# A change to a kernel

A Trainium2 kernel in Tile for eight cores. Each change is traced through the code before it is run; then its result is given, and at the end why.

## The inputs

From the reference program:

~~~python
kernel_name = 'mk_adj_ffn_d1_adj_r2_d6138a'
_drawn_inputs = setup_float32
def setup_float32(seed: int=0):
    np.random.seed(seed)
    _w = jnp.asarray
    def _rec_inputs():
        import jax
        import jax.numpy as jnp
        _gk = jax.random.key(0)
        x = -0.0005207 + 1.001 * jax.random.normal(jax.random.fold_in(_gk, 1), (4096, 128), jnp.float32)
        _w = (1.0 + jnp.arange(4096, dtype=jnp.float32)) ** (-0.5)
        _w = _w / _w.mean()
        _pij = jnp.clip(0.000976562 * _w[:, None] * _w[None, :], 0.0, 1.0)
        _a = jax.random.uniform(jax.random.fold_in(_gk, 2), (4096, 4096)) < _pij
        _a = jnp.logical_or(_a, jnp.swapaxes(_a, -1, -2))
        _a = jnp.logical_or(_a, jnp.eye(4096, dtype=bool))
        _af = _a.astype(jnp.float32)
        _af = _af * jax.random.uniform(jax.random.fold_in(_gk, 3), (4096, 4096), jnp.float32, 0.05, 2.05)
        adj = _af
        return (x, adj)
    x, adj = _rec_inputs()
    def _L0_gnn_setup():
        import jax, jax.numpy as jnp
        import numpy as np
        N = 4096
        D = 128
        CUTOFF = 1.0
        MU = 1.0
        SIGMA = 0.5
        def sensitivity(r, mu, sigma):
            return jnp.exp(-(1.0 / r - 1.0 / mu) ** 2 / (2.0 * sigma * sigma))
        key = jax.random.key(0)
        k_z, k_d, k_w = jax.random.split(key, 3)
        z = jax.random.normal(k_z, (N, D), dtype=jnp.float32)
        dist_matrix = jax.random.uniform(k_d, (N, N), dtype=jnp.float32) * 2.0 + 0.05
        W = jax.random.normal(k_w, (D, D), dtype=jnp.float32)
        B = jnp.zeros((D,), dtype=jnp.float32)
        return {'z': z, 'dist_matrix': dist_matrix, 'W': W, 'B': B}
    _L0_gnn_all = _L0_gnn_setup()
    _L0_gnn_in = {k: v for k, v in _L0_gnn_all.items() if k in ('W', 'B')}
    del _L0_gnn_all
    def _L0_ffn_setup():
        import jax, jax.numpy as jnp
        import numpy as np
        N_EXPERTS = 8
        TOP_K = 2
        key = jax.random.key(0)
        ks = jax.random.split(key, 5)
        B, T, C, E, H = (8, 1024, 128, 8, 341)
        scale = 1.0 / np.sqrt(C)
        return {'x': jax.random.normal(ks[0], (B, T, C), dtype=jnp.float32), 'router_w': jax.random.normal(ks[1], (E, C), dtype=jnp.float32) * scale, 'w1': jax.random.normal(ks[2], (E, H, C), dtype=jnp.float32) * scale, 'w2': jax.random.normal(ks[3], (E, C, H), dtype=jnp.float32) * (1.0 / np.sqrt(H)), 'w3': jax.random.normal(ks[4], (E, H, C), dtype=jnp.float32) * scale}
    _L0_ffn_all = _L0_ffn_setup()
    _L0_ffn_in = {k: v for k, v in _L0_ffn_all.items() if k in ('router_w', 'w1', 'w2', 'w3')}
    del _L0_ffn_all
    return {'x': x, 'adj': adj, 'L0_gnn_W': _L0_gnn_in['W'], 'L0_gnn_B': _L0_gnn_in['B'], 'L0_ffn_router_w': _L0_ffn_in['router_w'], 'L0_ffn_w1': _L0_ffn_in['w1'], 'L0_ffn_w2': _L0_ffn_in['w2'], 'L0_ffn_w3': _L0_ffn_in['w3']}
def setup_float32(seed=0):
    import zlib
    import numpy as np
    out = dict(_drawn_inputs(seed))
    spreads = {'L0_gnn_B': (0.0, 0.418)}
    factors = {}
    for name, (base, spread) in spreads.items():
        noise = np.random.default_rng([zlib.crc32(name.encode()), seed]).standard_normal(out[name].shape)
        drawn = base * np.exp(spread * noise) if base else spread * noise
        out[name] = jnp.asarray(drawn.astype(out[name].dtype))
    for name, factor in factors.items():
        out[name] = (out[name] * factor).astype(out[name].dtype)
    return out
def setup_inputs():
    return {k: jnp.asarray(v).astype(jnp.bfloat16) for k, v in setup_float32(0).items()}
~~~

## The kernel

This version passes the check below.

~~~python
import math
import concourse.bass as bass
from concourse import mybir
from concourse.kernels.custom_comms.operand import DstId, remote_transfer
from concourse.libnrt import PhysicalAddress, get_dma_mask_from_physical, logical_to_physical_core_id
from concourse.masks import make_identity
A = mybir.ActivationFunctionType
O = mybir.AluOpType
X = mybir.AxisListType.X
BF = mybir.dt.bfloat16
F16 = mybir.dt.float16
F32 = mybir.dt.float32
I16 = mybir.dt.int16
EG = mybir.EngineType
PSUM = bass.MemoryType.PSUM
GROUPS = [list(range(8))]
E, H, C = 8, 341, 128
HC = (128, 128, 85)
WSLOT = 2 * H + 3 * C
B0 = 1.0 / 18.03125
SUM = 8.5
LO_BITS = float(0x3D80)
BIG = 1152.0
BELOW1 = 1.0 - 2.0**-9
PE_SUM = (0, 1, 2)
SIGN = {0: 0, 1: 0, 2: 0, 5: 1024}
RT2 = math.sqrt(2.0)
GC = math.sqrt(math.pi) / 2
UNITS = [
    (0, 0, 512),
    (0, 512, 512),
    (0, 1024, 1024),
    (0, 2048, 2048),
    (1, 0, 2048),
    (1, 2048, 2048),
    (2, 0, 2048),
    (2, 2048, 2048),
    (3, 0, 2048),
    (3, 2048, 1024),
    (3, 3072, 1024),
]
NU = len(UNITS)
def input_shard_spec():
    m = ("core_a", "core_b", "hbm")
    return {
        "adj": (m, None),
        "x": (m, None),
        "L0_ffn_w1": (m, None, None),
        "L0_ffn_w2": (m, None, None),
        "L0_ffn_w3": (m, None, None),
    }
def kernel(tc, ins, outs):
    nc = tc.nc
    x, adj = ins["x"], ins["adj"]
    out = outs[0]
    V, S, G, T = nc.vector, nc.scalar, nc.gpsimd, nc.tensor
    with (
        tc.sbuf_pool(name="const", bufs=1) as cp,
        tc.sbuf_pool(name="adj", bufs=6) as ap,
        tc.sbuf_pool(name="work", bufs=3) as wp,
        tc.sbuf_pool(name="small", bufs=2) as sp,
        tc.tile_pool(name="psum", bufs=1, space=PSUM) as pp,
        tc.tile_pool(name="dram", bufs=1, space=bass.MemoryType.DRAM) as dp,
    ):
        def bank(nm, tag="t"):
            return pp.tile([128, 512], F32, name=nm, tag=tag, bufs={"t": 5, "acc": 2, "misc": 1}[tag])
        man = tc.manual_schedule(engines={EG.PE, EG.Activation, EG.DVE, EG.Pool})
        man.__enter__()
        xt = cp.tile([128, 4, C], BF, name="xt")
        adj4 = adj[:, :].rearrange("(p b) j -> b p j", b=4)
        rt = {}
        def load(u):
            b, c0, n = UNITS[u]
            rt[u] = ap.tile([128, n], BF, name=f"r{u}", tag="r")
            nc.sync.dma_start(out=rt[u][:], in_=adj4[b, :, c0 : c0 + n])
        load(0)
        nc.sync.dma_start(out=xt[:], in_=x[:, :].rearrange("(b p) f -> p b f", p=128))
        wg = cp.tile([128, C], BF, name="wg")
        S.dma_start(out=wg[:], in_=ins["L0_gnn_W"][:, :])
        bg = cp.tile([128, C], BF, name="bg")
        S.dma_start(out=bg[:], in_=ins["L0_gnn_B"][:].unsqueeze(0).to_broadcast([128, C]))
        w1 = cp.tile([128, 3, C], BF, name="w1")
        w3 = cp.tile([128, 3, C], BF, name="w3")
        w2 = cp.tile([128, H], BF, name="w2")
        rw = cp.tile([8, C], BF, name="rw")
        for u in range(1, 5):
            load(u)
        for wt, nm in ((w1, "L0_ffn_w1"), (w3, "L0_ffn_w3")):
            nc.sync.dma_start(out=wt[:, 0:2, :], in_=ins[nm][0, 0:256, :].rearrange("(k p) c -> p k c", p=128))
            nc.sync.dma_start(out=wt[0:85, 2, :], in_=ins[nm][0, 256:341, :])
        nc.sync.dma_start(out=w2[:], in_=ins["L0_ffn_w2"][0, :, :])
        nc.sync.dma_start(out=rw[:], in_=ins["L0_ffn_router_w"][:, :])
        load(5)
        xr = cp.tile([128, 4, C], BF, name="xr")
        nc.sync.dma_start(out=xr[:], in_=x[:, :].rearrange("(p b) f -> p b f", b=4))
        for u in range(6, NU):
            load(u)
        ident = cp.tile([128, 128], BF, name="ident")
        make_identity(nc, ident[:])
        identf = cp.tile([128, 128], F16, name="identf")
        G.tensor_copy(identf[:], ident[:])
        cen = cp.tile([128, 128], BF, name="cen")
        V.tensor_scalar(out=cen[:], in0=ident[:], scalar1=-1.0 / C, scalar2=None, op0=O.add)
        zeros = cp.tile([128, 512], BF, name="zeros")
        V.memset(zeros[:], 0.0)
        sumt = cp.tile([128, 1], F32, name="sumt")
        G.memset(sumt[:], SUM)
        identm = cp.tile([128, 128], BF, name="identm")
        V.tensor_scalar(out=identm[:], in0=ident[:], scalar1=-BIG / 2, scalar2=None, op0=O.mult)
        ident85 = cp.tile([128, 128], BF, name="ident85")
        V.tensor_scalar(out=ident85[:], in0=ident[:], scalar1=SUM, scalar2=None, op0=O.mult)
        mhalf = cp.tile([128, 4], F32, name="mhalf")
        G.memset(mhalf[:], -0.5)
        half = cp.tile([128, 8], F32, name="half")
        G.memset(half[:], 0.5)
        epst = cp.tile([128, 1], F32, name="epst")
        G.memset(epst[:], 1e-5)
        warm = cp.tile([128, 1], F32, name="warm")
        S.activation(warm[:], epst[:], A.Derivative_Erf)
        mine = cp.tile([128, 4, C], BF, name="mine")
        msg = cp.tile([128, 8, 4, C], BF, name="msg")
        wmine = cp.tile([128, WSLOT], BF, name="wmine")
        wall = cp.tile([128, 8, WSLOT], BF, name="wall")
        allo = cp.tile([128, 8, 4, C], BF, name="allo")
        G.memset(wmine[:, 2 * H + 2 * C :], 0.0)
        G.memset(allo[:].rearrange("p r b f -> p (r b f)").bitcast(F32), 0.0)
        ccm = tc.collective(replica_groups=GROUPS, shared_outs=[msg[:], wall[:], allo[:]], sems=4)
        cc = ccm.__enter__()
        mv = cp.tile([128, 4, 2], F32, name="mv")
        ve1 = cp.tile([128, 4], F32, name="ve1")
        rs1 = cp.tile([128, 4], F32, name="rs1")
        wc = cp.tile([128, C], BF, name="wc")
        xtT = cp.tile([128, 512], BF, name="xtT")
        mraw = cp.tile([128, 4, C], BF, name="mraw")
        def message():
            sts = [cp.tile([128, V.BN_STATS_DIM], F32, name=f"st{b}") for b in range(4)]
            for b in range(4):
                V.bn_stats(out=sts[b][:], in_=xt[:, b, :])
            for b in range(4):
                V.bn_aggr(out=mv[:, b, :], in_=sts[b][:])
            G.tensor_scalar(out=ve1[:], in0=mv[:, :, 1], scalar1=1.0, scalar2=1e-5, op0=O.mult, op1=O.add)
            G.tensor_tensor(out=rs1[:], in0=ve1[:], in1=mhalf[:], op=O.pow)
            warm_pe(3)
            wcp = bank("wcp", "misc")
            T.matmul(wcp[:, 0:C], cen[:], wg[:], start=True, stop=True)
            S.copy(wc[:], wcp[:, 0:C])
            xp = bank("xp")
            xpb = xp[:].bitcast(BF)[:, 0:512]
            for b in range(4):
                T.transpose(xpb[:, b * 128 : (b + 1) * 128], xt[:, b, :], ident[:])
            S.copy(xtT[:], xpb)
            warm_pe(2)
            mp = bank("mp")
            for b in range(4):
                T.matmul(mp[:, b * C : (b + 1) * C], xtT[:, b * 128 : (b + 1) * 128], wc[:], start=True, stop=True)
            return mp
        def message_act(mp):
            for b in range(4):
                S.activation(mraw[:, b, :], mp[:, b * C : (b + 1) * C], A.Copy, scale=rs1[:, b : b + 1])
        def message_out():
            V.tensor_tensor(
                out=mine[:], in0=mraw[:], in1=bg[:].unsqueeze(1).to_broadcast([128, 4, C]), op=O.add
            )
        y0s, ts, gs, ms, y1s = {}, {}, {}, {}, {}
        def st_t(u):
            st_y0(u)
            st_t2(u)
        def st_y0(u):
            b, c0, n = UNITS[u]
            r = rt[u]
            y0s[u] = wp.tile([128, n], BF, name=f"y0_{u}", tag="y0")
            V.tensor_scalar(
                out=y0s[u][:].bitcast(I16), in0=r[:].bitcast(I16), scalar1=LO_BITS, scalar2=-1.0, op0=O.max, op1=O.mult
            )
        def st_t2(u):
            b, c0, n = UNITS[u]
            ts[u] = wp.tile([128, n], F16, name=f"t_{u}", tag="t")
            V.tensor_tensor(out=ts[u][:], in0=rt[u][:], in1=y0s[u][:], op=O.mult)
        def warm_pe(k):
            for _ in range(k):
                w = bank("warm")
                T.matmul(w[:], zeros[:, 0:128], zeros[:], start=True, stop=True)
        def psplit(u):
            n = UNITS[u][2]
            return 0 if u == 2 else n if n < 2048 else 1536 if u == 8 else 1152 if u > 4 else 1024
        def st_g(u):
            n = UNITS[u][2]
            h = n // 2
            p = psplit(u)
            y1s[u] = wp.tile([128, n], F16, name=f"y1_{u}", tag="y1", bufs=4)
            if u in PE_SUM:
                gs[u] = ts[u]
                for c in range(p, n, 512):
                    q = slice(c, c + 512)
                    G.tensor_tensor(out=y1s[u][:, q], in0=ts[u][:, q], in1=y0s[u][:, q], op=O.mult)
                return
            gs[u] = wp.tile([128, n], F16, name=f"g_{u}", tag="g")
            h = n if u == NU - 1 else 1152 if 5 <= u <= 8 else h
            if u in (4, NU - 1):
                V.tensor_scalar(out=gs[u][:, 0:h], in0=ts[u][:, 0:h], scalar1=1.0, scalar2=SUM, op0=O.mult, op1=O.add)
            else:
                S.activation(gs[u][:, 0:h], ts[u][:, 0:h], A.Identity, bias=sumt[:])
            if h < n:
                G.tensor_scalar(out=gs[u][:, h:n], in0=ts[u][:, h:n], scalar1=1.0, scalar2=SUM, op0=O.mult, op1=O.add)
            if p < n:
                G.tensor_tensor(out=y1s[u][:, p:n], in0=gs[u][:, p:n], in1=y0s[u][:, p:n], op=O.mult)
        def st_y(u):
            n = UNITS[u][2]
            h = psplit(u)
            if h == 0:
                return
            V.tensor_tensor(out=y1s[u][:, 0:h], in0=gs[u][:, 0:h], in1=y0s[u][:, 0:h], op=O.mult)
        def st_sign(u):
            n = UNITS[u][2]
            ms[u] = wp.tile([128, n], BF, name=f"m_{u}", tag="m", bufs=4)
            k = SIGN.get(u, n)
            if k < n:
                S.activation(ms[u][:, k:], rt[u][:, k:], A.Sign, bias=-BELOW1)
        def st_m(u):
            k = SIGN.get(u, UNITS[u][2])
            if k:
                V.tensor_scalar(
                    out=ms[u][:, 0:k], in0=rt[u][:, 0:k], scalar1=1.0, scalar2=-BIG, op0=O.is_ge, op1=O.mult
                )
        wTs = {}
        def st_T(u, qs=None):
            b, c0, n = UNITS[u]
            for q in range(n // 512) if qs is None else qs:
                sgn = q * 512 >= SIGN.get(u, n)
                tp = bank(f"tp{u}_{q}")
                for j in range(4):
                    s = slice(q * 512 + j * 128, q * 512 + (j + 1) * 128)
                    d = tp[:, j * 128 : (j + 1) * 128]
                    T.matmul(d, y1s[u][:, s], identf[:], start=True, stop=False)
                    if u in PE_SUM:
                        T.matmul(d, y0s[u][:, s], ident85[:], start=False, stop=False)
                    T.matmul(d, ms[u][:, s], identm[:] if sgn else ident[:], start=False, stop=True)
                wT = cp.tile([128, 512], BF, name=f"wT{u}_{q}")
                S.activation(
                    wT[:], tp[:], A.Derivative_Erf, bias=RT2 * (B0 * BIG / 2 - 1.0) if sgn else -RT2, scale=-B0 * RT2
                )
                wTs[b, c0 // 512 + q] = wT
        def st_main(u, qs=None):
            b, c0, n = UNITS[u]
            for q in range(n // 512) if qs is None else qs:
                main(b, c0 // 512 + q)
        accs = {}
        def main(b, k):
            if k == 0:
                accs[b] = bank(f"acc{b}", "acc")
            for j in range(4):
                T.matmul(
                    accs[b][:, 0:C], wTs[b, k][:, j * 128 : (j + 1) * 128], msg[:, k, j, :],
                    start=k == 0 and j == 0, stop=k == 7 and j == 3,
                )
        x2 = cp.tile([128, 4, C], F32, name="x2")
        xn = cp.tile([128, 4, C], BF, name="xn")
        xT = cp.tile([128, 4, 128], BF, name="xT")
        lg = cp.tile([128, 4, 8], F32, name="lg")
        rwT = cp.tile([128, 8], BF, name="rwT")
        mv2, rs2 = {}, {}
        def ln2a_steps(b):
            V.scalar_tensor_tensor(
                out=x2[:, b, :], in0=accs[b][:, 0:C], scalar=GC, in1=xr[:, b, :], op0=O.mult, op1=O.add
            )
            yield
            st = sp.tile([128, V.BN_STATS_DIM], F32, tag="st")
            V.bn_stats(out=st[:], in_=x2[:, b, :])
            yield
            mv2[b] = cp.tile([128, 2], F32, name=f"mv2_{b}")
            V.bn_aggr(out=mv2[b][:], in_=st[:])
            ve = sp.tile([128, 1], F32, tag="ve")
            G.tensor_scalar(out=ve[:], in0=mv2[b][:, 1:2], scalar1=1.0, scalar2=1e-5, op0=O.mult, op1=O.add)
            rs2[b] = cp.tile([128, 1], F32, name=f"rs2_{b}")
            G.tensor_tensor(out=rs2[b][:], in0=ve[:], in1=mhalf[:, 0:1], op=O.pow)
        def ln2a(b):
            for _ in ln2a_steps(b):
                pass
        def ln2b(b):
            V.tensor_scalar(
                out=xn[:, b, :], in0=x2[:, b, :], scalar1=mv2[b][:, 0:1], scalar2=rs2[b][:], op0=O.subtract, op1=O.mult
            )
        def ln2b_act(b):
            nb = sp.tile([128, 1], F32, tag="nb")
            G.tensor_scalar(out=nb[:], in0=mv2[b][:, 0:1], scalar1=rs2[b][:], scalar2=-1.0, op0=O.mult, op1=O.mult)
            S.activation(xn[:, b, :], x2[:, b, :], A.Identity, bias=nb[:], scale=rs2[b][:])
        tbs = {}
        def tr(b, evac=True):
            tbs[b] = bank(f"xnT{b}", "misc")
            tbb = tbs[b][:].bitcast(BF)[:, 0:128]
            T.transpose(tbb, xn[:, b, :], ident[:])
            if evac:
                trc(b)
        def trc(b):
            S.copy(xT[:, b, :], tbs[b][:].bitcast(BF)[:, 0:128])
        def lgp(b):
            T.matmul(tbs[b][:, 256:264], xT[:, b, :], rwT[:], start=True, stop=True)
        def lgc(b):
            V.tensor_copy(lg[:, b, :], tbs[b][:, 256:264])
        gates = cp.tile([128, 4, 128], BF, name="gates")
        sh = [128, 2, 8]
        def gate(g):
            bs = slice(2 * g, 2 * g + 2)
            def t(nm, shape=sh):
                return cp.tile(shape, F32, name=f"{nm}_{g}")
            top, d, mk, ex, ge = t("top"), t("d"), t("mk"), t("ex"), t("ge")
            zs, ss, dn, rd = (t(nm, [128, 2]) for nm in ("zs", "ss", "dn", "rd"))
            z = t("z")
            for b in range(2):
                V.max(out=top[:, b, :], in_=lg[:, 2 * g + b, :])
                V.tensor_tensor(
                    out=d[:, b, :], in0=top[:, b, 0:1].to_broadcast([128, 8]), in1=lg[:, 2 * g + b, :], op=O.subtract
                )
                G.tensor_tensor(out=z[:, b, :], in0=d[:, b, :], in1=half[:], op=O.pow)
                yield
            V.tensor_tensor(out=mk[:], in0=lg[:, bs, :], in1=top[:, :, 1:2].to_broadcast(sh), op=O.is_ge)
            yield
            S.activation(ex[:], z[:], A.Derivative_Erf)
            yield
            V.tensor_tensor(out=ge[:], in0=ex[:], in1=mk[:], op=O.mult)
            V.tensor_reduce(out=zs[:], in_=ex[:], axis=X, op=O.add)
            yield
            V.tensor_reduce(out=ss[:], in_=ge[:], axis=X, op=O.add)
            yield
            V.scalar_tensor_tensor(out=dn[:], in0=zs[:], scalar=1e-9, in1=ss[:], op0=O.mult, op1=O.add)
            yield
            V.reciprocal(rd[:], dn[:])
            yield
            V.tensor_tensor(out=gates[:, bs, 0:E], in0=ge[:], in1=rd[:].unsqueeze(2).to_broadcast(sh), op=O.mult)
        def gate_pool(g):
            bs = slice(2 * g, 2 * g + 2)
            def t(nm, shape=sh):
                return cp.tile(shape, F32, name=f"{nm}_{g}")
            top, d, mk, ex, ge = t("top"), t("d"), t("mk"), t("ex"), t("ge")
            th, num, den, rec = t("th"), t("num"), t("den"), t("rec")
            zs, ss, ze, dn, rd = (t(nm, [128, 2]) for nm in ("zs", "ss", "ze", "dn", "rd"))
            V.max(out=top[:, 0, :], in_=lg[:, 2 * g, :])
            yield
            V.max(out=top[:, 1, :], in_=lg[:, 2 * g + 1, :])
            V.tensor_tensor(out=d[:], in0=lg[:, bs, :], in1=top[:, :, 0:1].to_broadcast(sh), op=O.subtract)
            V.tensor_tensor(out=mk[:], in0=lg[:, bs, :], in1=top[:, :, 1:2].to_broadcast(sh), op=O.is_ge)
            S.activation(th[:], d[:], A.Tanh, scale=0.5)
            G.tensor_scalar(out=den[:], in0=th[:], scalar1=-1.0, scalar2=1.0, op0=O.mult, op1=O.add)
            G.tensor_scalar(out=num[:], in0=th[:], scalar1=1.0, scalar2=1.0, op0=O.mult, op1=O.add)
            yield
            V.reciprocal(rec[:], den[:])
            G.tensor_tensor(out=ex[:], in0=num[:], in1=rec[:], op=O.mult)
            G.tensor_tensor(out=ge[:], in0=ex[:], in1=mk[:], op=O.mult)
            yield
            V.tensor_reduce(out=zs[:], in_=ex[:], axis=X, op=O.add)
            V.tensor_reduce(out=ss[:], in_=ge[:], axis=X, op=O.add)
            G.tensor_scalar(out=ze[:], in0=zs[:], scalar1=1e-9, scalar2=0.0, op0=O.mult, op1=O.add)
            G.tensor_tensor(out=dn[:], in0=ze[:], in1=ss[:], op=O.add)
            yield
            V.reciprocal(rd[:], dn[:])
            V.tensor_tensor(out=gates[:, bs, 0:E], in0=ge[:], in1=rd[:].unsqueeze(2).to_broadcast(sh), op=O.mult)
        fin = cp.tile([128, 4, C], BF, name="fin")
        XG, H1, H3, SL, HH, Y = {}, {}, {}, {}, {}, {}
        def xtg(g):
            return xT[:, 2 * g : 2 * g + 2, :].rearrange("p b f -> p (b f)")
        gbs = {}
        def gate_dma(g, eng):
            tp = bank(f"gt{g}")
            for b in range(2):
                T.matmul(
                    tp[:, b * 128 : (b + 1) * 128], gates[:, 2 * g + b, :], ident[:], start=True, stop=True
                )
            gT = cp.tile([E, 256], BF, name=f"gT{g}")
            (S.copy if eng is S else V.tensor_copy)(gT[:], tp[0:E, 0:256])
            for q in range(1, 4):
                gbs[g, q] = cp.tile([128, 2, 256], BF, name=f"gb{g}_{q}")
                for e in range(2):
                    r = 2 * q + e
                    nc.sync.dma_start(
                        out=gbs[g, q][:, e, :], in_=gT[r : r + 1, :].unsqueeze(1).to_broadcast([1, 128, 256])
                    )
        GS = {}
        def xg_tile(g, q):
            XG[g, q] = wp.tile([128, 2, 256], BF, name=f"xg{g}_{q}", tag="xg", bufs=5)
            return XG[g, q]
        def xg_dma(g, q, eng):
            xg = xg_tile(g, q)
            for e in range(2):
                eng.tensor_tensor(out=xg[:, e, :], in0=gbs[g, q][:, e, :], in1=xtg(g), op=O.mult)
        def gate_pe(g, q):
            gp = bank(f"gp{g}_{q}", "misc")
            for e in range(2):
                for b in range(2):
                    o = (e * 2 + b) * 128
                    T.matmul(
                        gp[:, o : o + 128],
                        gates[:, 2 * g + b, 2 * q + e : 2 * q + e + 1].to_broadcast([128, 128]),
                        ident[:], start=True, stop=True,
                    )
            GS[g, q] = gp
        def xg_pe(g, q):
            V.tensor_tensor(
                out=xg_tile(g, q)[:], in0=GS[g, q][:].rearrange("p (e t) -> p e t", e=2),
                in1=xtg(g).unsqueeze(1).to_broadcast([128, 2, 256]), op=O.mult,
            )
        def m_h1_pe(g, i):
            q, k = divmod(i, 3)
            n, o = HC[k], k * 128
            h1 = bank(f"h1_{g}_{i}")
            for e in range(2):
                T.matmul(
                    h1[0:n, e * 256 : (e + 1) * 256], wall[:, 2 * q + e, o : o + n], xtg(g), start=True, stop=True
                )
            H1[g, i] = h1
        def m_h1(g, i):
            m_h1_pe(g, i)
            m_h1_act(g, i)
        def m_h1_act(g, i):
            n = HC[i % 3]
            h1 = H1[g, i]
            s = wp.tile([128, 512], BF, name=f"s_{g}_{i}", tag="s", bufs=5)
            S.activation(s[0:n, :], h1[0:n, :], A.Silu)
            SL[g, i] = s
        def m_h3(g, i):
            q, k = divmod(i, 3)
            n, o = HC[k], H + k * 128
            h3 = bank(f"h3_{g}_{i}")
            for e in range(2):
                T.matmul(
                    h3[0:n, e * 256 : (e + 1) * 256], wall[:, 2 * q + e, o : o + n], XG[g, q][:, e, :],
                    start=True, stop=True,
                )
            H3[g, i] = h3
        def m_mul(g, i):
            n = HC[i % 3]
            h3 = H3[g, i]
            h = wp.tile([128, 512], BF, name=f"h_{g}_{i}", tag="h", bufs=6)
            w = 256 if (g, i) == (1, 11) else 512
            for c in range(0, 512, w):
                V.tensor_tensor(
                    out=h[0:n, c : c + w], in0=h3[0:n, c : c + w], in1=SL[g, i][0:n, c : c + w], op=O.mult
                )
            HH[g, i] = h
        def m_w2(g, i):
            q, k = divmod(i, 3)
            n = HC[k]
            if i == 0:
                Y[g] = bank(f"y{g}", "acc")
            for e in range(2):
                for b in range(2):
                    T.matmul(
                        Y[g][:, b * C : (b + 1) * C], HH[g, i][0:n, e * 256 + b * 128 : e * 256 + (b + 1) * 128],
                        wall[0:n, 2 * q + e, 2 * H + k * C : 2 * H + (k + 1) * C],
                        start=i == 0 and e == 0 and b == 0, stop=i == 11 and e == 1, skip_group_check=True,
                    )
        def m_out(g):
            bs = slice(2 * g, 2 * g + 2)
            V.tensor_tensor(
                out=fin[:, bs, :], in0=Y[g][:, 0:256].rearrange("p (b f) -> p b f", b=2), in1=x2[:, bs, :], op=O.add
            )
        def m_out_pool(g):
            bs = slice(2 * g, 2 * g + 2)
            ys = cp.tile([128, 2, C], F32, name=f"ys{g}")
            S.copy(ys[:], Y[g][:, 0:256].rearrange("p (b f) -> p b f", b=2))
            G.tensor_tensor(out=fin[:, bs, :], in0=ys[:], in1=x2[:, bs, :], op=O.add)
        def weights():
            for wt, o in ((w1, 0), (w3, H)):
                tp = bank("wtp")
                tpb = tp[:].bitcast(BF)
                for k, n in enumerate(HC):
                    T.transpose(tpb[:, k * 128 : k * 128 + n], wt[0:n, k, :], ident[0:n, 0:n])
                S.copy(wmine[:, o : o + H], tpb[:, 0:H])
            yield
            tp = bank("wtp2")
            tpb = tp[:].bitcast(BF)[:, 0:384].rearrange("p (k c) -> p k c", k=3)
            for k, n in enumerate(HC):
                T.transpose(tpb[0:n, k, :], w2[:, k * 128 : k * 128 + n], ident[:])
            w2o = wmine[:, 2 * H :].rearrange("p (k c) -> p k c", k=3)
            S.copy(w2o[:, 0:2, :], tpb[:, 0:2, :])
            S.copy(w2o[0:85, 2, :], tpb[0:85, 2, :])
            rp = bank("rp", "misc")
            rpb = rp[:].bitcast(BF)[:, 0:8]
            T.transpose(rpb, rw[:], ident[0:8, 0:8])
            S.copy(rwT[:], rpb)
        def bcast(dst, src, sem):
            inc = cc.remote_dma_broadcast_einops(dst, src, remote_sem=sem, repeat="R p f -> S p R f")
            cc.wait_inc(sem, inc, acquire=[dst])
        def to_rank0(b0, nb, sem):
            for arm in tc.SwitchCoreId([EG.Pool], n=256):
                first = arm.logical - arm.logical % 8
                phys = [logical_to_physical_core_id(first + r, arm.node_id_4, trn_type="TRN2") for r in range(8)]
                rank = phys.index(arm.pa.phys)
                masks = [get_dma_mask_from_physical(p, phys[0]) for p in phys]
                if rank == 0:
                    cc.wait_inc(sem, sum(m.bit_count() for m in masks[1:]), acquire=[allo[:, 1:8, b0 : b0 + nb, :]])
                else:
                    to = PhysicalAddress.from_phys(phys[0])
                    cc.remote_dma_fused(
                        [
                            remote_transfer(
                                dst_ids=[DstId(rid=to.rid, pnc=to.pnc)], dma_engine_mask=masks[rank],
                                remote_sem=sem.sem, src=fin[:, b0 : b0 + nb, :], dst=allo[:, rank, b0 : b0 + nb, :],
                            )
                        ]
                    )
        outv = out[:, :].rearrange("(c p b) f -> p c b f", p=128, b=4)
        def store(b0, nb, eng):
            bs = slice(b0, b0 + nb)
            nc.sync.dma_start(out=outv[:, 0, bs, :], in_=fin[:, bs, :])
            nc.sync.dma_start(out=outv[:, 1:4, bs, :], in_=allo[:, 1:4, bs, :])
            eng.dma_start(out=outv[:, 4:8, bs, :], in_=allo[:, 4:8, bs, :])
        st_t(0)
        st_g(0)
        mp = message()
        st_sign(0)
        st_sign(1)
        st_t(1)
        st_y(0)
        warm_pe(1)
        st_g(1)
        st_y0(2)
        message_act(mp)
        st_T(0)
        warm_pe(2)
        st_t2(2)
        st_sign(2)
        st_g(2)
        st_y(1)
        message_out()
        bcast(msg[:].rearrange("p r b f -> p r (b f)"), mine[:].rearrange("p b f -> p (b f)"), cc.sems[0])
        st_T(1)
        warm_pe(3)
        gA = gate(0)
        for u in range(3, NU):
            if u != 5:
                st_y0(u)
            if u in (7, 9):
                next(l2)
            if u == 6:
                st_m(5)
                st_t2(u)
            st_y(u - 1)
            if u in (7, 9):
                next(l2, None)
            st_sign(u)
            if u != 6:
                st_t2(u)
            if u == 10:
                lgc(1)
                next(gA)
            if u == 4:
                st_y0(5)
            st_g(u)
            if u != 5:
                st_m(u)
            if u == 9:
                st_main(7, (0, 1))
                st_T(8, (0, 1))
                lgc(0)
                ln2b(1)
                tr(1)
                next(gA)
                st_T(8, (2, 3))
                st_main(7, (2,))
                lgp(1)
                st_main(7, (3,))
            elif 6 <= u < 9:
                st_main(u - 2, (0, 1))
                st_T(u - 1)
                st_main(u - 2, (2, 3))
            elif u == 4:
                st_T(3, (0, 1))
                next(wts, None)
                st_T(3, (2, 3))
            else:
                st_T(u - 1)
            if u == 10:
                G.memset(gates[:].rearrange("p b e -> p (b e)").bitcast(F32), 0.0)
                st_y(NU - 1)
                next(gA)
                next(gA)
                st_main(NU - 3, (0, 1))
                st_T(NU - 1)
            if u == 3:
                wts = weights()
                next(wts)
            if u == 4:
                bcast(wall[:], wmine[:], cc.sems[1])
            for v in {4: (0, 1, 2), 6: (), 7: (), 8: (), 9: (), 10: ()}.get(u, (u - 2,) if u > 4 else ()):
                st_main(v)
            if u == 6:
                l2 = ln2a_steps(0)
                next(l2)
            if u == 7:
                ln2b(0)
                tr(0)
            if u == 8:
                lgp(0)
                l2 = ln2a_steps(1)
                next(l2)
        for _ in gA:
            pass
        for i in range(3):
            m_h1(0, i)
        gate_dma(0, V)
        gate_pe(0, 0)
        st_main(NU - 3, (2, 3))
        st_main(NU - 2)
        xg_pe(0, 0)
        ln2a(2)
        m_h3(0, 0)
        m_h3(0, 1)
        st_main(NU - 1)
        gB = gate_pool(1)
        l3 = ln2a_steps(3)
        steps = [(g, i) for g in range(2) for i in range(12)]
        for n, (g, i) in enumerate(steps):
            if n == 11:
                xg_pe(1, 0)
            if n == 6:
                lgc(3)
                next(gB)
            if n in (7, 8):
                next(gB)
            if n == 9:
                for _ in gB:
                    pass
            m_mul(g, i)
            if n == 1:
                ln2b_act(2)
                xg_dma(0, 1, V)
                next(l3)
            if n == 2:
                next(l3)
                xg_dma(0, 2, G)
                next(l3, None)
            if n == 4:
                ln2b(3)
                xg_dma(0, 3, G)
            if n == 5:
                lgc(2)
                next(gB)
            if n == 13:
                m_out(0)
                xg_dma(1, 1, V)
            if n == 12:
                xg_dma(1, 2, G)
                xg_dma(1, 3, G)
            if 0 < n < 18 and n not in (2, 5, 6, 11, 14):
                m_h3(*steps[n + 1])
            if n in (17, 19, 20):
                m_h3(*steps[n + 2])
            if n == 10:
                gate_pe(1, 0)
                gate_dma(1, S)
            if n == 5:
                m_h1_pe(*steps[8])
                m_w2(*steps[4])
                tr(3)
                m_h1_act(*steps[8])
            elif n + 3 < 24:
                m_h1(*steps[n + 3])
            if n == 18:
                m_h3(*steps[n + 2])
            if n == 20:
                m_w2(*steps[n - 2])
                m_h3(*steps[n + 3])
            if n == 2:
                m_h3(*steps[3])
            if n >= 1 and n not in (5, 19):
                m_w2(*steps[n - 1])
            if n in (5, 11, 14):
                m_h3(*steps[n + 1])
            if n == 2:
                tr(2)
            if n == 4:
                lgp(2)
            if n == 5:
                m_h3(*steps[7])
                lgp(3)
            if n == 13:
                to_rank0(0, 2, cc.sems[2])
                store(0, 2, nc.sync)
        m_w2(1, 11)
        m_out(1)
        to_rank0(2, 2, cc.sems[3])
        store(2, 2, S)
        man.__exit__(None, None, None)
        ccm.__exit__(None, None, None)
~~~

## The check

Each version is built for the chip and then run in the instruction-level simulator with its race detector on. The run must end, and the outputs must be finite and agree with the reference within bounds. A version can fail by a data race, a semaphore race, a deadlock, NaN or inf, wrong values, a read of memory that it has not written, or a refusal by the build. The simulator fills memory that was never written with NaN and refuses most reads of bytes that still belong to an earlier tile. Tile gives a tile its slot at its first write; tiles of one tag take their slots in the order in which the code first writes them, while other ready work may be reordered; a deadlock over slots is found when the kernel is built.

## Change 1, to the kernel above

~~~diff
--- before.py
+++ after.py
@@ -379,9 +379,13 @@
             XG[g, q] = wp.tile([128, 2, 256], BF, name=f"xg{g}_{q}", tag="xg", bufs=5)
             return XG[g, q]
         def xg_dma(g, q, eng):
+            for _ in xg_dma_steps(g, q, eng):
+                pass
+        def xg_dma_steps(g, q, eng):
             xg = xg_tile(g, q)
             for e in range(2):
                 eng.tensor_tensor(out=xg[:, e, :], in0=gbs[g, q][:, e, :], in1=xtg(g), op=O.mult)
+                yield
         def gate_pe(g, q):
             gp = bank(f"gp{g}_{q}", "misc")
             for e in range(2):
@@ -612,10 +616,12 @@
         for n, (g, i) in enumerate(steps):
             if n == 11:
                 xg_pe(1, 0)
+            if n == 5:
+                lgc(2)
+                next(gB)
             if n == 6:
                 lgc(3)
-                next(gB)
-            if n in (7, 8):
+            if n in (6, 7, 8):
                 next(gB)
             if n == 9:
                 for _ in gB:
@@ -623,18 +629,16 @@
             m_mul(g, i)
             if n == 1:
                 ln2b_act(2)
-                xg_dma(0, 1, V)
                 next(l3)
-            if n == 2:
+                xg1 = xg_dma_steps(0, 1, V)
+                next(xg1)
                 next(l3)
+                next(xg1)
+                next(l3, None)
                 xg_dma(0, 2, G)
-                next(l3, None)
-            if n == 4:
+                xg_dma(0, 3, G)
+            if n == 3:
                 ln2b(3)
-                xg_dma(0, 3, G)
-            if n == 5:
-                lgc(2)
-                next(gB)
             if n == 13:
                 m_out(0)
                 xg_dma(1, 1, V)
@@ -648,11 +652,11 @@
             if n == 10:
                 gate_pe(1, 0)
                 gate_dma(1, S)
-            if n == 5:
-                m_h1_pe(*steps[8])
-                m_w2(*steps[4])
+            if n == 4:
+                m_h1_pe(*steps[7])
+                m_w2(*steps[3])
                 tr(3)
-                m_h1_act(*steps[8])
+                m_h1_act(*steps[7])
             elif n + 3 < 24:
                 m_h1(*steps[n + 3])
             if n == 18:
@@ -662,7 +666,7 @@
                 m_h3(*steps[n + 3])
             if n == 2:
                 m_h3(*steps[3])
-            if n >= 1 and n not in (5, 19):
+            if n >= 1 and n not in (4, 19):
                 m_w2(*steps[n - 1])
             if n in (5, 11, 14):
                 m_h3(*steps[n + 1])
~~~

### Trace

1. Hunks in order.
 - `xg_dma` now drains a new generator `xg_dma_steps`, which yields after each of two `tensor_tensor` writes into a tile of tag `xg` (bufs 5).
 - Loop head: `lgc(2)` and the first `next(gB)` go before `m_mul` at n=5. They touch `lg`, `tbs[2]` and the gate tiles.
 - At n=1, all three advances of `l3`, both halves of `xg_dma_steps(0, 1, V)` and the two Pool products for (0,2) and (0,3) are issued together. `ln2b(3)` moves from n=4 to n=3.
 - The special block with `m_h1_pe`, `m_w2`, `tr(3)` and `m_h1_act` moves from n=5 to n=4, with steps 7 and 3 in place of 8 and 4. It touches PSUM tags `t`, `acc` and `misc`, plus `xT` and `xn`.
 - The exclusion of the general `m_w2(*steps[n - 1])` changes from n in (5, 19) to n in (4, 19).

2. Does the generator still write both halves of `XG[0, 1]`? The first `next(xg1)` runs `xg = xg_tile(g, q)` and the e=0 product. The second resumes at the `yield` and runs e=1. The generator is not exhausted, but only the loop's end is left. Other callers go through `for _ in xg_dma_steps(...)`, which runs both. `XG[0, 1]` is whole before `m_h3(*steps[3])` at n=2. For `xg` slots, the order of first writes is (0,0), (0,1), (0,2), (0,3), (1,0), so five tiles fit five slots. (1,2), at n=12, reuses the slot of (0,0), whose last reader is h3 of step 2. The order of these writes is as before.

3. Is `gB` advanced the right number of times? Once at n=5, once each at n=6, 7 and 8, and the rest is drained at n=9. Before the change it was also once at 5, 6, 7 and 8. The first advance runs `V.max(out=top[:, 0, :], in_=lg[:, 2 * g, :])` with g=1, which reads `lg[:, 2, :]`, written by `lgc(2)` on the line before. The second runs after `lgc(3)` and reads `lg[:, 3, :]`. Only the place relative to `m_mul(0, 5)` differs on DVE.

4. Is `l3` complete before `ln2b(3)`? At n=1, `next(l3)` runs the `x2` write, the next runs `bn_stats`, and `next(l3, None)` runs `bn_aggr` and the two Pool instructions that write `rs2[3]`. `ln2b(3)` at n=3 reads `mv2[3]` and `rs2[3]`, both created and written two trips earlier. The Pool instructions of `l3` precede the (0,2) and (0,3) products on the Pool queue, and these read `gbs[0, 2]`, `gbs[0, 3]` and `xtg(0)`, written by `gate_dma(0, V)` and `trc` ahead of the loop. No cycle comes from these lines.

5. Do the moved `m_w2` calls still cover each step once and in order? At n=4 the special block issues `m_w2(*steps[3])` and the general line is skipped. At n=5 the general line issues step 4. Neither is doubled or lost. `m_h1` for step 7 comes at n=4 from the special block, and step 8 at n=5 from the `elif`. The order of tag `t` writes around there stays h3_5, h1_7, h1_8, h3_6, h3_7, since the `n in (5, 11, 14)` line still puts h3_6 after h1_8.

6. Is the `misc` bank free for `tr(3)` at n=4? `tr` executes `tbs[b] = bank(f"xnT{b}", "misc")`, and `bank` gives `misc` one buffer. Users around this point are as follows.
 - n=2, near the end: `tr(2)` transposes into `xnT2`, then `trc(2)` copies it out.
 - n=4, in the special block: `tr(3)` transposes into `xnT3`.
 - n=4, near the end of the trip: `if n == 4: lgp(2)`, which executes `T.matmul(tbs[b][:, 256:264], ...)` into `xnT2`.
 - n=5, head: `lgc(2)` reads `tbs[2][:, 256:264]` on DVE.
 - n=5, end: `lgp(3)`. n=6, head: `lgc(3)`.

7. Did a hunk move `lgp(2)`? No. The line `if n == 4: lgp(2)` stands after the general `m_w2` and is in no hunk. Before the change the sequence was `tr(2)` at n=2, `lgp(2)` at the end of n=4, then `lgc(2)` and `tr(3)` both within n=5, so `xnT2` had seen its last reader in code order before `xnT3` was first written. Now `tr(3)` stands one trip earlier and ahead of both.

8. Trip n=4 by hand on the PE queue: `m_h3(*steps[5])` (n=4 is inside 0 < n < 18 and not excluded), the two matmuls of `m_h1_pe(*steps[7])`, the four of `m_w2(*steps[3])`, the transpose into `xnT3`, and last the matmul of `lgp(2)` into `xnT2`. The code enters `tc.manual_schedule(engines={EG.PE, EG.Activation, EG.DVE, EG.Pool})`, so PE keeps this order, and `lgp(2)` cannot be pulled ahead of the transpose. The TensorE page of the Trainium skill adds that matmuls start and complete in program order; only weight loads may be pulled ahead.

9. What does the transpose wait for? The single `misc` slot belongs to `xnT2` until every access to it is finished. Those accesses include the `lgp(2)` matmul and the `lgc(2)` read. So the `xnT3` transpose waits for the release of `xnT2`, the release needs `lgp(2)`, and `lgp(2)` is behind the transpose on PE. That closes a cycle. `lgc(2)` on DVE in turn needs `lgp(2)`, and it is issued only at n=5.

10. Could the release happen early, after `trc(2)`, so that the fault would be a read of a stale tile? A tile's release depends on all its accessors, and `tbs[2]` remains the `xnT2` tile object that `lgp(2)` and `lgc(2)` name. The slot is therefore not given away early; the wait is what results. A `bank` call alone takes no slot, but the transpose is a first write, so the claim falls exactly there.

11. Does another `misc` user change this? `gate_pe(0, 0)` was released by `xg_pe(0, 0)` before the loop, and `gate_pe(1, 0)` comes at n=10. Neither lies between `tr(2)` and `tr(3)`.

12. Weighing: the generator split, the `gB` count, the `l3` order and the `m_w2` bookkeeping hold. The move of `tr(3)` above `lgp(2)` makes a one-buffer PSUM tag wait on an instruction later in the same fixed PE order. This holds on every schedule and depends on no timing. The forecast is a slot deadlock, found while the kernel is built.

Verdict before the run: it deadlocks (chance of passing: 3 in 100).

### Result

The version deadlocked.

~~~text
concourse.bass_interp.DeadlockException: Deadlock detected!
Tile xnT3_1091 (needed by I-1092, InstMatmult from kernel.py::291) is waiting for a slot of tag 'misc' of pool 'psum' (bufs=1); all of that tag's slots are held by xnT2_1061.
If the tiles on a line above must be live at the same time, raise bufs= for their tag or give some of them another tag.
Core 0, ins I-1093, InstTensorCopy from kernel.py::295 deadlocked waiting for instruction I-1092, InstMatmult from kernel.py::291 to complete in instruction I-1093
Core 0, ins I-1095, InstActivation from kernel.py::421 deadlocked waiting for instruction I-1093, InstTensorCopy from kernel.py::295 to start in instruction I-1095
Core 0, ins I-1096, InstMatmult from kernel.py::297 deadlocked waiting for instruction I-1092, InstMatmult from kernel.py::291 to start in instruction I-1096
Core 0, ins I-1097, InstTensorCopy from kernel.py::299 deadlocked waiting for instruction I-1096, InstMatmult from kernel.py::297 to complete in instruction I-1097
Core 0, ins I-1112, InstMax from kernel.py::337 deadlocked waiting for instruction I-1097, InstTensorCopy from kernel.py::299 to complete in instruction I-1112
Core 0, ins I-1114, InstTensorTensor from kernel.py::439 deadlocked waiting for instruction I-1112, InstMax from kernel.py::337 to start in instruction I-1114
Core 0, ins I-1116, InstMatmult from kernel.py::410 deadlocked waiting for instruction I-1096, InstMatmult from kernel.py::297 to start in instruction I-1116
Core 0, ins I-1117, InstMatmult from kernel.py::410 deadlocked waiting for instruction I-1116, InstMatmult from kernel.py::410 to start in instruction I-1117
Core 0, ins I-1119, InstActivation from kernel.py::421 deadlocked waiting for instruction I-1117, InstMatmult from kernel.py::410 to complete in instruction I-1119
Core 0, ins I-1119, InstActivation from kernel.py::421 deadlocked waiting for instruction I-1116, Ins
~~~

## Trying a fix

Step 9 found it: I-1092, the transpose at line 291, wants the 'misc' slot of `xnT2_1061` for `xnT3_1091`, while I-1096, `lgp(2)` at line 297, waits behind it. The repair must put `lgp(2)` and `lgc(2)` before `tr(3)`, keeping `tr(3)` early and bufs=1.

~~~diff
--- before.py
+++ after.py
@@ -617,10 +617,9 @@
             if n == 11:
                 xg_pe(1, 0)
-            if n == 5:
+            if n == 4:
                 lgc(2)
-                next(gB)
             if n == 6:
                 lgc(3)
-            if n in (6, 7, 8):
+            if n in (5, 6, 7, 8):
                 next(gB)
             if n == 9:
@@ -673,5 +672,5 @@
             if n == 2:
                 tr(2)
-            if n == 4:
+            if n == 3:
                 lgp(2)
             if n == 5:
~~~

`xnT2` now sees its transpose and copy at n=2, `lgp(2)` at the end of n=3 and `lgc(2)` at the head of n=4, all before `tr(3)`. `gB` still advances once at n=5 to 8. No tile is added, and h1_7 takes a 't' slot whose reader was issued earlier. The remaining risk is a second fault hidden by the first, in the moved products or `l3`; walking their queues shows no backward wait. Chance of passing: 93 in 100.

The patched version passed the check.

The run confirms that the reordered version builds and passes; the patched version was not run on a chip. The patch cures the fault and keeps `tr(3)` at n=4. In the patched order `m_mul(0, 4)` stands behind `lgc(2)` on DVE. "The repair must put `lgp(2)` and `lgc(2)` before `tr(3)`" is too strict for `lgc(2)`. By the printed order, moving `lgp(2)` alone already breaks this cycle: with `lgc(2)` left at the head of n=5, the transpose would wait for a DVE read that needs nothing behind the transpose. That smaller patch was not run.

## Why change 1 failed

Tile keeps a slot for its tile until the last access, and `manual_schedule` keeps PE in code order. The rule that decides is the two together: a first write in a one-buffer tag must not stand ahead, on its own engine, of an access to the tile that holds the slot, nor of an instruction that such an access on another engine waits for. Before the change, `lgp(2)` ended trip 4 and `lgc(2)` preceded `tr(3)` in trip 5, which protected these lines.

On a chip. The build stops while the instructions are being ordered, so no program exists and nothing reaches a chip.

The trace in hindsight. Steps 6 to 9 decided it and hold: the one-buffer tag, `lgp(2)` left in place, the PE order of trip 4, and the cycle.

Step 10 leaned on the rule that release waits for all accessors; "held by xnT2_1061" settles that doubt. The trace named no second fault, and the patched version's pass showed none.

To carry over. When an instruction that first writes a tile of a one-buffer tag is moved earlier in a manually ordered engine, list every remaining access to the tag's previous tile, and check that none on the same engine now stands after the moved write, and that none on another engine waits, directly or through others, for an instruction that stands after it. A tag with more buffers needs the same check, for the tiles that hold all its slots at that write, but there it is enough that one of them passes it.
